# A change to a kernel

A Trainium2 kernel in raw Bass for eight cores. Each change is traced through the code before it is run; then its result is given, and at the end why.

## The inputs

From the reference program:

~~~python
kernel_name = 'mk_seq_preln_d1_jaxref_1024_35d2e1'
def setup_inputs(seed: int = 0):
    np.random.seed(seed)
    _w = jnp.asarray
    def _L0_attn_setup():
        import jax, jax.numpy as jnp
        import numpy as np
        EMBED = 1024
        N_HEAD = 16
        HEAD_DIM = EMBED // N_HEAD
        key = jax.random.key(seed)
        ks = jax.random.split(key, 9)
        def xavier(k, shape, fan_in, fan_out):
            bound = float(np.sqrt(6.0 / (fan_in + fan_out)))
            return jax.random.uniform(k, shape, jnp.float32, -bound, bound)
        x = jax.random.normal(ks[0], (4, 2048, EMBED), jnp.float32)
        wq = xavier(ks[1], (N_HEAD, EMBED, HEAD_DIM), EMBED, HEAD_DIM)
        wk = xavier(ks[2], (N_HEAD, EMBED, HEAD_DIM), EMBED, HEAD_DIM)
        wv = xavier(ks[3], (N_HEAD, EMBED, HEAD_DIM), EMBED, HEAD_DIM)
        bq = jnp.zeros((N_HEAD, 1, HEAD_DIM), jnp.float32)
        bk = jnp.zeros((N_HEAD, 1, HEAD_DIM), jnp.float32)
        bv = jnp.zeros((N_HEAD, 1, HEAD_DIM), jnp.float32)
        bnd = 1.0 / float(np.sqrt(EMBED))
        wo = jax.random.uniform(ks[4], (EMBED, EMBED), jnp.float32, -bnd, bnd)
        bo = jax.random.uniform(ks[5], (EMBED,), jnp.float32, -bnd, bnd)
        return {'x': x, 'wq': wq, 'bq': bq, 'wk': wk, 'bk': bk, 'wv': wv, 'bv': bv, 'wo': wo, 'bo': bo}
    _L0_attn_in = _L0_attn_setup()
    def _L0_ffn_setup():
        import jax, jax.numpy as jnp
        import numpy as np
        D_IN, D_HID = (1024, 4096)
        def _ternary(key, shape):
            return jax.random.randint(key, shape, -1, 2).astype(jnp.float32)
        def _tlin(x, w, s):
            return jnp.einsum('bsi,oi->bso', x, w) * s
        key = jax.random.key(seed)
        ks = jax.random.split(key, 12)
        inv = lambda fan: 1.0 / np.sqrt(fan).astype(np.float32)
        return {'x': jax.random.normal(ks[0], (4, 2048, D_IN), dtype=jnp.float32), 'w1_w': _ternary(ks[1], (D_HID, D_IN)), 'w1_s': jax.random.uniform(ks[2], (D_HID,), dtype=jnp.float32) * inv(D_IN), 'w2_w': _ternary(ks[3], (D_HID, D_IN)), 'w2_s': jax.random.uniform(ks[4], (D_HID,), dtype=jnp.float32) * inv(D_IN), 'h1_w': _ternary(ks[5], (D_HID, D_HID)), 'h1_s': jax.random.uniform(ks[6], (D_HID,), dtype=jnp.float32) * inv(D_HID), 'h2_w': _ternary(ks[7], (D_HID, D_HID)), 'h2_s': jax.random.uniform(ks[8], (D_HID,), dtype=jnp.float32) * inv(D_HID), 'w3_w': _ternary(ks[9], (D_IN, D_HID)), 'w3_s': jax.random.uniform(ks[10], (D_IN,), dtype=jnp.float32) * inv(D_HID)}
    _L0_ffn_in = _L0_ffn_setup()
    _d = {
        "L0_attn_x": _L0_attn_in["x"],
        "L0_attn_wq": _L0_attn_in["wq"],
        "L0_attn_bq": _L0_attn_in["bq"],
        "L0_attn_wk": _L0_attn_in["wk"],
        "L0_attn_bk": _L0_attn_in["bk"],
        "L0_attn_wv": _L0_attn_in["wv"],
        "L0_attn_bv": _L0_attn_in["bv"],
        "L0_attn_wo": _L0_attn_in["wo"],
        "L0_attn_bo": _L0_attn_in["bo"],
        "L0_ffn_w1_w": _L0_ffn_in["w1_w"],
        "L0_ffn_w1_s": _L0_ffn_in["w1_s"],
        "L0_ffn_w2_w": _L0_ffn_in["w2_w"],
        "L0_ffn_w2_s": _L0_ffn_in["w2_s"],
        "L0_ffn_h1_w": _L0_ffn_in["h1_w"],
        "L0_ffn_h1_s": _L0_ffn_in["h1_s"],
        "L0_ffn_h2_w": _L0_ffn_in["h2_w"],
        "L0_ffn_h2_s": _L0_ffn_in["h2_s"],
        "L0_ffn_w3_w": _L0_ffn_in["w3_w"],
        "L0_ffn_w3_s": _L0_ffn_in["w3_s"],
    }
    _x0 = _d["L0_attn_x"]
    _d["L0_attn_x"] = jax.random.normal(jax.random.fold_in(jax.random.key(seed), 1), (8, 2048, 1024), dtype=_x0.dtype)
    del _x0
    return _d
~~~

## The kernel

This version passes the check below. Parts that the changes do not touch are left out, as marked.

~~~python
import numpy as np
from contextlib import ExitStack
import concourse.bass as bass
import concourse.mybir as mybir
from concourse.bass_utils import run_bass_kernel_spmd
F32 = mybir.dt.float32
BF16 = mybir.dt.bfloat16
AF = mybir.ActivationFunctionType
ALU = mybir.AluOpType
AX = mybir.AxisListType
B, S, D, H, E, HID = 8, 2048, 1024, 16, 64, 4096
KD = D // 128
KH = HID // 128
NPAIR = H // 2
TC = S // 128
# ... lines 16 to 18 left out
AR = {
# ... lines 20 to 28 left out
    "vt_sb":   (65536,  33280),
# ... lines 30 to 33 left out
    "pbuf":    (107392, 8192),
# ... lines 35 to 57 left out
    "act_bf":  (179200, 32768),
}
ARENA_SIZE = 211968
def build_nc():
# ... lines 62 to 94 left out
    s1_sb = nc.alloc_sbuf_tensor("s1_sb", [128, KH], F32)[:]
    s2_sb = nc.alloc_sbuf_tensor("s2_sb", [128, KH], F32)[:]
    sh1_sb = nc.alloc_sbuf_tensor("sh1_sb", [128, KH], F32)[:]
    sh2_sb = nc.alloc_sbuf_tensor("sh2_sb", [128, KH], F32)[:]
    s3_sb = nc.alloc_sbuf_tensor("s3_sb", [128, KD], F32)[:]
    arena_base = (nc.sbuf_base + 31) & ~31
    assert arena_base + ARENA_SIZE <= nc.sbuf_top, (
        f"arena overflow: base={arena_base} size={ARENA_SIZE} top={nc.sbuf_top}")
    def arena(name, shape, dtype, as_name=None):
        off, sz = AR[name]
        esz = 2 if dtype == BF16 else 4
        nbytes = int(np.prod(shape[1:])) * esz
        assert nbytes <= sz, (name, nbytes, sz)
        return nc.alloc_sbuf_tensor_at(as_name or name, shape, dtype,
                                       offset=arena_base + off)[:]
    ones_sb = arena("ones", [1, 128], F32)
    bvr_sb = arena("bvr", [1, 1024], F32)
    onescol_sb = arena("ones1", [128, 1], F32)
    onescol_bf = arena("ones2", [128, 1], BF16)
    bqs = arena("bqs", [128, 8], F32)
    bks = arena("bks", [128, 8], F32)
    cneg = arena("cneg", [128, NPAIR], F32)
    act_bf = arena("act_bf", [128, KD * S], BF16)
    xbuf = arena("xbuf", [128, KD * S], F32)
    xsq = arena("xsq", [128, 2 * S], F32)
    sqbf1 = arena("sqbf1", [128, 2 * S], BF16)
    rowbuf1 = arena("rowbuf1", [1, 2 * S], F32)
    wv_sb = arena("wvld", [128, 8192], BF16)
    wk_sb = arena("wkld", [128, 8192], BF16)
    wq_sb = arena("wqld", [128, 8192], BF16)
    q_sb = arena("q_sb", [128, NPAIR * S], BF16)
    k_sb = arena("k_sb", [128, NPAIR * S], BF16)
    vt_sb = arena("vt_sb", [128, TC * 16 * 65], BF16)
    bvrep_sb = arena("bvrep", [128, 1024], F32)
    q2buf = arena("q2buf", [128, S], BF16)
    crow = arena("crow", [1, 32], F32)
    denom_sb = arena("denom", [16, S], F32)
    selpair_sb = arena("selpair", [16, NPAIR * 128], F32)
    pbuf = arena("pbuf", [128, 2 * S], BF16)
    dtmp = arena("dtmp", [65, 2 * 1024], F32)
    wo_sb = arena("wo_sb", [128, 8192], BF16)
    attn_n = arena("attn_n", [128, NPAIR * S], BF16)
    x2buf = arena("x2buf", [128, KD * S], F32)
    rtile = arena("rtile", [16, S], F32)
    xrb = arena("xrb", [128, 2 * S], F32)
    xsq2 = arena("xsq2", [128, 2 * S], F32)
    sqbf2 = arena("sqbf2", [128, 2 * S], BF16)
    rowbuf2 = arena("rowbuf2", [1, 2 * S], F32)
    raw = arena("raw", [128, 2 * 8192], BF16)
    wsum = arena("wsum", [128, 5 * 2048], BF16)
    c1buf = arena("c1buf", [128, 512], F32)
    c2buf = arena("c2buf", [128, 512], F32)
    silu_t = [arena("c1buf", [128, 1024], BF16, "silu0"),
              arena("c2buf", [128, 1024], BF16, "silu1")]
    btile = arena("btile", [128, 2 * 1024], BF16)
    MOFF = [s * 16384 for s in range(7)] + [AR["act_bf"][0], AR["act_bf"][0] + 16384]
    mats = [nc.alloc_sbuf_tensor_at("mat%d" % s, [128, 8192], BF16,
                                    offset=arena_base + MOFF[s])[:] for s in range(9)]
    x2r = [nc.alloc_sbuf_tensor_at("x2r%d" % s, [128, 2048], F32,
                                   offset=arena_base + MOFF[s])[:] for s in range(9)]
    ostg = [nc.alloc_sbuf_tensor_at("ostg%d" % s, [128, 2048], F32,
                                    offset=arena_base + MOFF[s] + 8192)[:] for s in range(9)]
    n = {"v": 0, "sc": 0, "pe": 0, "exp": 0, "att": 0, "scx": 0, "dcp": 0}
    es = ExitStack()
    with es:
        s_x = es.enter_context(nc.semaphore("s_x"))
        s_const = es.enter_context(nc.semaphore("s_const"))
        s_wqkv = es.enter_context(nc.semaphore("s_wqkv"))
        s_small = es.enter_context(nc.semaphore("s_small"))
        s_v = es.enter_context(nc.semaphore("s_v"))
        s_sc = es.enter_context(nc.semaphore("s_sc"))
        s_pe = es.enter_context(nc.semaphore("s_pe"))
        s_exp = es.enter_context(nc.semaphore("s_exp"))
        s_att = es.enter_context(nc.semaphore("s_att"))
        s_scx = es.enter_context(nc.semaphore("s_scx"))
        s_dcp = es.enter_context(nc.semaphore("s_dcp"))
        s_xr0 = es.enter_context(nc.semaphore("s_xr0"))
        s_xr1 = es.enter_context(nc.semaphore("s_xr1"))
        s_x2st = es.enter_context(nc.semaphore("s_x2st"))
        s_dd0 = es.enter_context(nc.semaphore("s_dd0"))
        s_vt = es.enter_context(nc.semaphore("s_vt"))
        s_qk = es.enter_context(nc.semaphore("s_qk"))
        s_cg = es.enter_context(nc.semaphore("s_cg"))
        s_xe = es.enter_context(nc.semaphore("s_xe"))
        s_dd1 = es.enter_context(nc.semaphore("s_dd1"))
        sxr = [s_xr0, s_xr1]
        sdd = [s_dd0, s_dd1]
        def vop(v, meth, *a, **kw):
            v.wait_ge(s_v, n["v"])
            getattr(v, meth)(*a, **kw).then_inc(s_v, 1)
            n["v"] += 1
            return n["v"]
        def scop(sc, meth, *a, **kw):
            sc.wait_ge(s_sc, n["sc"])
            getattr(sc, meth)(*a, **kw).then_inc(s_sc, 1)
            n["sc"] += 1
            return n["sc"]
        def emit_layernorm(src, xsqb, sqbf, rowb, tag):
            rowm = rowb[0:1, 0:S]
            rowr = rowb[0:1, S:2 * S]
            rowt = xsqb[0:1, 0:S]
            rowu = xsqb[0:1, S:2 * S]
            with (
                nc.psum_tensor("ps_sx" + tag, [1, S], F32) as ps_sx,
                nc.psum_tensor("ps_sq" + tag, [1, S], F32) as ps_sq,
            ):
                with nc.Block() as blk:
                    pe0ln = n["pe"]
                    @blk.scalar
                    def _(sc):
                        for k in range(KD):
                            if k >= 2:
                                sc.wait_ge(s_pe, pe0ln + k - 1)
                            scop(sc, "activation", sqbf[:, (k % 2) * S:(k % 2) * S + S],
                                 src[:, k * S:(k + 1) * S], AF.Square)
                    sc0 = n["sc"] - KD
                    @blk.tensor
                    def _(t):
                        t.wait_ge(s_const, 32)
                        t.wait_ge(s_small, 16 * 10)
                        for k in range(KD):
                            for nn in range(4):
                                t.matmul(ps_sx[:, nn * 512:(nn + 1) * 512], onescol_sb,
                                         src[:, k * S + nn * 512: k * S + (nn + 1) * 512],
                                         start=(k == 0), stop=(k == KD - 1))
                            t.wait_ge(s_sc, sc0 + k + 1)
                            ins = None
                            for nn in range(4):
                                ins = t.matmul(
                                    ps_sq[:, nn * 512:(nn + 1) * 512], onescol_bf,
                                    sqbf[:, (k % 2) * S + nn * 512: (k % 2) * S + (nn + 1) * 512],
                                    start=(k == 0), stop=(k == KD - 1))
                            ins.then_inc(s_pe, 1)
                    n["pe"] += KD
                    @blk.vector
                    def _(v):
                        v.wait_ge(s_pe, n["pe"])
                        vop(v, "tensor_scalar_mul", rowm, ps_sx[:], 1.0 / D)
                        vop(v, "tensor_mul", rowu, rowm, rowm)
                        vop(v, "scalar_tensor_tensor", rowr, ps_sq[:], 1.0 / D,
                            rowu, ALU.mult, ALU.subtract)
                        vop(v, "tensor_scalar_add", rowu, rowr, LN_EPS)
                    @blk.scalar
                    def _(sc):
                        sc.wait_ge(s_v, n["v"])
                        scop(sc, "activation", rowt, rowu, AF.Ln)
                        scop(sc, "activation", rowt, rowt, AF.Exp, scale=-0.5)
                    @blk.vector
                    def _(v):
                        v.wait_ge(s_sc, n["sc"])
                        vop(v, "tensor_mul", rowr, rowt, rowt)
                        vop(v, "tensor_mul", rowr, rowr, rowu)
                        vop(v, "tensor_scalar", rowr, rowr, -0.5, 1.5,
                            ALU.mult, ALU.add)
                        vop(v, "tensor_mul", rowr, rowt, rowr)
            with (
                nc.psum_tensor("ps_mrep" + tag, [128, S], F32) as ps_mrep,
                nc.psum_tensor("ps_rrep" + tag, [128, S], F32) as ps_rrep,
            ):
                with nc.Block() as blk:
                    @blk.tensor
                    def _(t):
                        ins = None
                        for nn in range(4):
                            t.matmul(ps_mrep[:, nn * 512:(nn + 1) * 512], ones_sb,
                                     rowm[0:1, nn * 512:(nn + 1) * 512],
# ... lines 261 to 268 left out
                    def _(v):
                        v.wait_ge(s_pe, n["pe"])
                        for k in range(KD):
                            vop(v, "tensor_sub", xsqb[:, (k % 2) * S:(k % 2) * S + S],
                                src[:, k * S:(k + 1) * S], ps_mrep[:])
                            vop(v, "tensor_mul", act_bf[:, k * S:(k + 1) * S],
                                xsqb[:, (k % 2) * S:(k % 2) * S + S], ps_rrep[:])
        with nc.Block() as blk:
            @blk.gpsimd
            def _(g):
                g.dma_start(onescol_bf, onescol_c).then_inc(s_small, 16)
# ... lines 280 to 307 left out
        TQ = S // 4
        vt3 = vt_sb.rearrange("p (s e) -> p s e", e=65)
        ILIST = [(j, qq) for j in range(NPAIR) for qq in range(4)]
        NI = len(ILIST)
        exp0 = n["exp"]
        att0 = n["att"]
        scx0 = n["scx"]
        dcp0 = n["dcp"]
# ... lines 316 to 321 left out
                def _(v):
                    vop(v, "memset", vt3[:, :, 64:65], 1.0)
                @blk.tensor
                def _(t):
                    t.wait_ge(s_small, 16 * 10)
                    ins = None
                    for nn in range(2):
                        ins = t.matmul(ps_bv[:, nn * 512:(nn + 1) * 512], ones_sb,
                                       bvr_sb[0:1, nn * 512:(nn + 1) * 512],
                                       start=True, stop=True)
                    ins.then_inc(s_pe, 1)
                n["pe"] += 1
                @blk.vector
                def _(v):
                    v.wait_ge(s_pe, n["pe"])
                    vop(v, "tensor_copy", bvrep_sb, ps_bv[:])
        with (
            nc.psum_tensor("ps_sc", [128, 2 * 1024], F32) as ps_sc_g,
            nc.psum_tensor("ps_aE", [65, TQ], F32) as ps_aE_g,
            nc.psum_tensor("ps_aO", [65, TQ], F32) as ps_aO_g,
            nc.psum_tensor("ps_x", [128, 1024], F32) as ps_x_g,
        ):
            ps_sc = ps_sc_g[:]
            ps_aE = ps_aE_g[:]
            ps_aO = ps_aO_g[:]
            ps_x = ps_x_g[:]
            xu = {"n": 0, "xe": 0}
            dtmp_vals = {}
            proj_pe = {}
            vch_pe = {}
            s2q_val = [None] * (NPAIR + 1)
            s2k_val = [None] * (NPAIR + 1)
            pe_knrm = [0] * (NPAIR + 1)
            pe_crep = [0] * (NPAIR + 1)
            def pe_use_slot(t):
                if xu["n"] > 0:
                    t.wait_ge(s_xe, xu["n"])
            def emit_proj(t, j, which, hh):
                wsb = wq_sb if which == "q" else wk_sb
                pe_use_slot(t)
                ins = None
                for k in range(KD):
                    for nn in range(2):
                        ins = t.matmul(
                            ps_x[:, nn * 512:(nn + 1) * 512],
                            wsb[:, j * 1024 + k * 128: j * 1024 + (k + 1) * 128],
                            act_bf[:, k * S + hh * 1024 + nn * 512: k * S + hh * 1024 + (nn + 1) * 512],
                            start=(k == 0), stop=(k == KD - 1))
                ins.then_inc(s_pe, 1)
                n["pe"] += 1
                xu["n"] += 1
                proj_pe[(j, which, hh)] = n["pe"]
            def emit_vchunk(t, c):
                pe_use_slot(t)
                ins = None
                for k in range(KD):
                    for nn in range(2):
                        ins = t.matmul(
                            ps_x[:, nn * 512:(nn + 1) * 512],
                            act_bf[:, k * S + c * 128: k * S + (c + 1) * 128],
                            wv_sb[:, k * 1024 + nn * 512: k * 1024 + (nn + 1) * 512],
                            start=(k == 0), stop=(k == KD - 1))
                ins.then_inc(s_pe, 1)
                n["pe"] += 1
                xu["n"] += 1
                vch_pe[c] = n["pe"]
            def emit_scores(t, I, c):
                j, qq = ILIST[I]
                if c == 0 and qq == 0:
                    t.wait_ge(s_qk, j + 1)
                wv_ = exp0 + I * TC + c - 1
                if wv_ > 0:
                    t.wait_ge(s_exp, wv_)
                bufo = (c % 2) * 1024
                ins = None
                for hh in range(2):
                    p0 = hh * 64
                    ins = t.matmul(
                        ps_sc[:, bufo + hh * TQ: bufo + (hh + 1) * TQ],
                        k_sb[p0:p0 + 64, j * S + c * 128: j * S + (c + 1) * 128],
# ... lines 402 to 427 stand in the diff
            with nc.Block() as blk:
                def emit_evac_one(v, j, w, hh):
                    v.wait_ge(s_pe, proj_pe[(j, w, hh)])
                    dst = q_sb if w == "q" else k_sb
                    bias = bqs if w == "q" else bks
                    v.wait_ge(s_v, n["v"])
                    v.tensor_scalar(
                        dst[:, j * S + hh * 1024: j * S + (hh + 1) * 1024],
                        ps_x[:], QS, bias[:, j:j + 1],
                        ALU.mult, ALU.add).then_inc(s_xe, 1)
                    xu["xe"] += 1
                def emit_qk_tail(v, j):
                    v.wait_ge(s_xe, xu["xe"])
                    if j >= 1:
                        v.wait_ge(s_qk, j)
                    v.wait_ge(s_v, n["v"])
                    v.tensor_copy(fence_qk, k_sb[0:1, j * S: j * S + 1]).then_inc(s_qk, 1)
                    if j >= 1:
                        v.wait_ge(s_pe, pe_knrm[j - 1])
                    s2q_val[j] = vop(v, "tensor_mul", q2buf,
                                     q_sb[:, j * S:(j + 1) * S],
                                     q_sb[:, j * S:(j + 1) * S])
                def emit_norm(t, j, th, sval):
                    t.wait_ge(s_v, sval)
                    pe_use_slot(t)
                    ins = None
                    for nn in range(2):
                        ins = t.matmul(
                            ps_x[0:1, nn * 512:(nn + 1) * 512], onescol_bf,
                            q2buf[:, th * 1024 + nn * 512: th * 1024 + (nn + 1) * 512],
                            start=True, stop=True)
                    ins.then_inc(s_pe, 1)
                    n["pe"] += 1
                    xu["n"] += 1
                    return n["pe"]
                def v_reduce(v, pe_val, col):
                    v.wait_ge(s_pe, pe_val)
                    v.wait_ge(s_xe, xu["xe"])
                    v.wait_ge(s_v, n["v"])
                    v.reduce_max(crow[0:1, col:col + 1], ps_x[0:1, 0:1024],
                                 axis=AX.X).then_inc(s_xe, 1)
                    xu["xe"] += 1
                def emit_crep_T(t, j):
                    t.wait_ge(s_v, cscale_val[j])
                    pe_use_slot(t)
                    t.matmul(ps_x[:, 0:1], ones_sb, crow[0:1, 4:5],
                             start=True, stop=True).then_inc(s_pe, 1)
                    n["pe"] += 1
                    xu["n"] += 1
                    pe_crep[j] = n["pe"]
                def emit_cneg_V(v, j):
                    v.wait_ge(s_pe, pe_crep[j])
                    v.wait_ge(s_xe, xu["xe"])
                    v.wait_ge(s_v, n["v"])
                    v.tensor_copy(cneg[:, j:j + 1],
                                  ps_x[:, 0:1]).then_inc(s_xe, 1)
                    xu["xe"] += 1
                    v.wait_ge(s_xe, xu["xe"])
                    if j >= 1:
                        v.wait_ge(s_cg, j)
                    v.wait_ge(s_v, n["v"])
                    v.tensor_copy(fence_cg, cneg[0:1, j:j + 1]).then_inc(s_cg, 1)
                qn_pe = {}
                kn_pe = {}
                cscale_val = [None] * (NPAIR + 1)
                def c_qn_V(v, j):
                    v_reduce(v, qn_pe[(j, 0)], 9)
                    v_reduce(v, qn_pe[(j, 1)], 10)
                    v.wait_ge(s_xe, xu["xe"])
                    vop(v, "tensor_max", crow[0:1, 5:6],
                        crow[0:1, 9:10], crow[0:1, 10:11])
                    v.wait_ge(s_pe, qn_pe[(j, 1)])
                    s2k_val[j] = vop(v, "tensor_mul", q2buf,
                                     k_sb[:, j * S:(j + 1) * S],
                                     k_sb[:, j * S:(j + 1) * S])
                def c_kn_V(v, j):
                    v_reduce(v, kn_pe[(j, 0)], 9)
                    v_reduce(v, kn_pe[(j, 1)], 10)
                    v.wait_ge(s_xe, xu["xe"])
                    vop(v, "tensor_max", crow[0:1, 6:7],
                        crow[0:1, 9:10], crow[0:1, 10:11])
                    if j >= 1:
                        v.wait_ge(s_pe, pe_crep[j - 1])
                    vop(v, "tensor_add", crow[0:1, 4:5],
                        crow[0:1, 5:6], crow[0:1, 6:7])
                    cscale_val[j] = vop(v, "tensor_scalar_mul", crow[0:1, 4:5],
                                        crow[0:1, 4:5], -0.505)
                @blk.tensor
                def _(t):
                    t.wait_ge(s_wqkv, 16 * 3)
                    for w, hh in (("q", 0), ("q", 1), ("k", 0), ("k", 1)):
                        emit_proj(t, 0, w, hh)
                @blk.vector
                def _(v):
                    for w, hh in (("q", 0), ("q", 1), ("k", 0), ("k", 1)):
                        emit_evac_one(v, 0, w, hh)
                    emit_qk_tail(v, 0)
                @blk.tensor
                def _(t):
                    qn_pe[(0, 0)] = emit_norm(t, 0, 0, s2q_val[0])
                    qn_pe[(0, 1)] = emit_norm(t, 0, 1, s2q_val[0])
                @blk.vector
                def _(v):
                    c_qn_V(v, 0)
                @blk.tensor
                def _(t):
                    kn_pe[(0, 0)] = emit_norm(t, 0, 0, s2k_val[0])
                    kn_pe[(0, 1)] = emit_norm(t, 0, 1, s2k_val[0])
                    pe_knrm[0] = n["pe"]
                @blk.vector
                def _(v):
                    c_kn_V(v, 0)
                @blk.tensor
                def _(t):
                    emit_crep_T(t, 0)
                @blk.vector
                def _(v):
                    emit_cneg_V(v, 0)
                for j in range(NPAIR):
                    I0 = 4 * j
                    jn = j + 1
                    have_next = jn < NPAIR
                    if j == NPAIR - 1:
                        @blk.gpsimd
                        def _(g):
                            g.wait_ge(s_pe, proj_pe[(NPAIR - 1, "k", 1)])
                            g.dma_start(wo_sb, wo_d).then_inc(s_wqkv, 16)
                    for qq in range(4):
                        I = I0 + qq
                        @blk.tensor
                        def _(t, j=j, qq=qq, I=I, jn=jn, have_next=have_next):
                            side = {}
                            if qq == 0 and have_next:
                                ppos = (2, 6, 10, 14) if j == 0 else (0, 4, 8, 12)
                                for gi, (w, hh) in enumerate(
                                        (("q", 0), ("q", 1), ("k", 0), ("k", 1))):
                                    side.setdefault(ppos[gi], []).append(
                                        ("proj", jn, w, hh))
                                if j == 0:
                                    for c in range(TC):
                                        side.setdefault(c, []).insert(0, ("v", c))
                            elif qq == 1 and have_next:
                                side[1] = [("qn", jn, 0)]
                                side[3] = [("qn", jn, 1)]
                            elif qq == 2 and have_next:
                                side[1] = [("kn", jn, 0)]
                                side[3] = [("kn", jn, 1)]
                            elif qq == 3 and have_next:
# ... lines 576 to 585 stand in the diff
                                        emit_vchunk(t, item[1])
                                    elif kind == "proj":
                                        emit_proj(t, item[1], item[2], item[3])
                                    elif kind == "qn":
                                        qn_pe[(item[1], item[2])] = emit_norm(
                                            t, item[1], item[2], s2q_val[item[1]])
                                    elif kind == "kn":
                                        kn_pe[(item[1], item[2])] = emit_norm(
                                            t, item[1], item[2], s2k_val[item[1]])
                                        if item[2] == 1:
                                            pe_knrm[item[1]] = n["pe"]
# ... lines 597 to 604 stand in the diff
                                if j == 0:
                                    ppos = {2: ("q", 0), 6: ("q", 1),
                                            10: ("k", 0), 14: ("k", 1)}
                                    for c in range(TC):
                                        v.wait_ge(s_pe, vch_pe[c])
                                        v.wait_ge(s_v, n["v"])
                                        v.tensor_add(
                                            vt3[:, c * 16:(c + 1) * 16, 0:64],
                                            ps_x[:].rearrange("p (h e) -> p h e", e=64),
                                            bvrep_sb.rearrange("p (h e) -> p h e", e=64)
                                        ).then_inc(s_xe, 1)
                                        xu["xe"] += 1
                                        v.wait_ge(s_xe, xu["xe"])
                                        if c >= 1:
                                            v.wait_ge(s_vt, c)
                                        v.wait_ge(s_v, n["v"])
                                        v.tensor_copy(
                                            fence_vt,
                                            vt_sb[0:1, c * 16 * 65: c * 16 * 65 + 1]
                                        ).then_inc(s_vt, 1)
                                        if c in ppos:
                                            w, hh = ppos[c]
                                            emit_evac_one(v, jn, w, hh)
                                elif have_next:
                                    for w, hh in (("q", 0), ("q", 1),
                                                  ("k", 0), ("k", 1)):
                                        emit_evac_one(v, jn, w, hh)
                                if have_next:
                                    emit_qk_tail(v, jn)
                            elif qq == 1 and have_next:
                                c_qn_V(v, jn)
                            elif qq == 2 and have_next:
                                c_kn_V(v, jn)
                            elif qq == 3 and have_next:
                                emit_cneg_V(v, jn)
                            jj, qqq = ILIST[I]
                            v.wait_ge(s_att, att0 + (I + 1) * TC)
                            for kk, ps_a in ((2 * I, ps_aE), (2 * I + 1, ps_aO)):
                                if kk >= 2:
                                    v.wait_ge(sdd[kk % 2], 16 * (kk // 2))
                                dtmp_vals[kk] = vop(
                                    v, "tensor_copy",
                                    dtmp[64:65, (kk % 2) * 1024:(kk % 2) * 1024 + TQ],
                                    ps_a[64:65, :])
                            vop(v, "tensor_copy",
                                q_sb[0:64, jj * S + qqq * TQ: jj * S + (qqq + 1) * TQ],
                                ps_aE[0:64, :])
                            v.wait_ge(s_v, n["v"])
                            v.tensor_copy(
                                q_sb[64:128, jj * S + qqq * TQ: jj * S + (qqq + 1) * TQ],
                                ps_aO[0:64, :]).then_inc(s_dcp, 1)
                            n["dcp"] += 1
                    @blk.scalar
                    def _(sc, j=j, I0=I0):
                        for qq in range(4):
                            I = I0 + qq
                            for c in range(TC):
                                if qq == 0 and c == 0:
                                    sc.wait_ge(s_cg, j + 1)
                                sc.wait_ge(s_scx, scx0 + I * TC + c + 1)
                                wv_ = att0 + I * TC + c - 3
                                if wv_ > 0:
                                    sc.wait_ge(s_att, wv_)
                                sc.activation(
                                    pbuf[:, (c % 4) * 1024:(c % 4) * 1024 + 1024],
                                    ps_sc[:, (c % 2) * 1024:(c % 2) * 1024 + 1024],
                                    AF.Exp,
                                    bias=cneg[:, j:j + 1]).then_inc(s_exp, 1)
                    @blk.sync
                    def _(sy, j=j, I0=I0):
                        if j == 0:
                            sy.wait_ge(s_vt, TC)
                            sy.dma_start(selpair_sb, selpair_c).then_inc(s_const, 16)
                        for qq in range(4):
                            I = I0 + qq
                            jj, qqq = ILIST[I]
                            for kk, row in ((2 * I, 2 * jj), (2 * I + 1, 2 * jj + 1)):
                                sy.wait_ge(s_v, dtmp_vals[kk])
                                if kk >= 2:
                                    sy.wait_ge(sdd[kk % 2], 16 * (kk // 2))
                                sy.dma_start(
                                    denom_sb[row:row + 1, qqq * TQ:(qqq + 1) * TQ],
                                    dtmp[64:65, (kk % 2) * 1024:(kk % 2) * 1024 + TQ]
# ... lines 688 to 720 left out
        with nc.psum_tensor("ps_sxb", [1, S], F32) as ps_sxb:
# ... lines 722 to 788 left out
            with nc.psum_tensor("ps_sqb", [1, S], F32) as ps_sqb:
                with nc.Block() as blk:
# ... lines 791 to 799 left out
                    def _(t):
                        for k in range(KD):
                            t.wait_ge(s_sc, sq1 + k + 1)
                            ins = None
                            for nn in range(4):
                                ins = t.matmul(ps_sqb[:, nn * 512:(nn + 1) * 512],
                                               onescol_bf,
# ... lines 807 to 863 left out
        for lay, hf, ins_, fr, nxt, gb in stages:
            if lay in ("h1", "h2"):
                psrc += [(lay, i, i + NP) for i in range(NP)]
            elif lay == "w3":
# ... lines 868 to 883 left out
        for nm in ("w1", "w2", "m5", "m2", "m3", "m4", "m1", "m6", "m7",
# ... lines 885 to 890 left out
            sem[nm] = es.enter_context(nc.semaphore("f_" + nm))
        with nc.psum_tensor("ps_f", [128, 4096], F32) as ps_f:
# ... lines 893 to 898 left out
            with nc.Block() as blk:
# ... lines 900 to 904 left out
                def _(g):
# ... lines 906 to 928 left out
                    def wtile(hf, idx):
                        c, second = idx // 2, idx % 2
# ... lines 931 to 934 left out
                        g.dma_start(wslot(idx), (w2_d if second else w1_d)[m]
# ... lines 936 to 960 left out
                def _(sy):
                    sy.wait_ge(s_v, vnh[1])
                    sy.dma_start(xn1d, mats[8]).then_inc(sem["xsp"], 16)
                    for lay, hf, mi, fr, nxt, gb in stages:
# ... lines 965 to 982 left out
                        elif lay == "w3":
# ... lines 984 to 1008 left out
                def _(t):
# ... lines 1010 to 1031 left out
                    for lay, hf, mi, fr, nxt, gb in stages:
                        if lay == "w12":
                            for q in range(2 * NP):
# ... lines 1035 to 1042 left out
                                for second in range(2):
                                    idx = 2 * c + second
                                    t.wait_ge(sem["wl%d" % (idx % 4)], 16 * (idx // 4 + 1))
                                    if c >= 2:
                                        t.wait_ge(sem["gate" if second else "silu"], c - 1)
                                    wt = wslot(idx)
                                    ins = None
                                    for k in range(KD):
                                        for nn in range(2):
                                            ins = t.matmul(
                                                half(c, second)[:, nn * 512:(nn + 1) * 512],
# ... lines 1054 to 1056 left out
                                    ins.then_inc(sem["w2" if second else "w1"], 1)
# ... lines 1058 to 1110 left out
                def _(sc):
                    sc.wait_ge(s_x2st, 16 * KD)
                    for lay, hf, mi, fr, nxt, gb in stages:
# ... lines 1114 to 1126 left out
                        for i in range(NP3 if lay == "w3" else NP):
# ... lines 1128 to 1142 left out
                            elif i == 0:
                                sc.wait_ge(sem["sp0"], 16 * 8 * lb)
                            elif i == 1:
# ... lines 1146 to 1346 left out
    ins = inputs
# ... lines 1348 to 1401 left out
~~~

## The check

Each version is built for the chip and then run in the instruction-level simulator with its race detector on. The run must end, and the outputs must be finite and agree with the reference within bounds. A version can fail by a data race, a semaphore race, a deadlock, NaN or inf, wrong values, a read of memory that it has not written, or a refusal by the build. The simulator fills memory that was never written with NaN and refuses most reads of bytes that still belong to an earlier tile.

## Change 1, to the kernel above

~~~diff
--- before.py
+++ after.py
@@ -402,26 +402,30 @@
                         q_sb[p0:p0 + 64, j * S + qq * TQ: j * S + (qq + 1) * TQ],
                         start=True, stop=True)
                 ins.then_inc(s_scx, 1)
-            def emit_att(t, I, c, exp_wait=False):
+            def emit_round(t, a, second):
+                I, c = a // TC, a % TC
                 j, qq = ILIST[I]
-                if exp_wait:
-                    t.wait_ge(s_exp, exp0 + I * TC + c + 1)
-                if c == 0 and I >= 1:
-                    t.wait_ge(s_dcp, dcp0 + I)
-                if I == 0:
-                    t.wait_ge(s_vt, c + 1)
-                elif I == 1 and c == 0:
-                    t.wait_ge(s_vt, TC)
+                if not second:
+                    t.wait_ge(s_exp, exp0 + a + 1)
+                    if c == 0 and I >= 1:
+                        t.wait_ge(s_dcp, dcp0 + I)
+                    if I == 0:
+                        t.wait_ge(s_vt, c + 1)
+                    elif I == 1 and c == 0:
+                        t.wait_ge(s_vt, TC)
                 sb = (c % 4) * 1024
+                swap = (a % 2) ^ (1 if second else 0)
                 ins = None
-                for hh, ps_a in ((0, ps_aE), (1, ps_aO)):
+                for p0 in (0, 64):
+                    hh = (p0 // 64) ^ swap
                     vslot = (c * 16 + 2 * j + hh) * 65
                     ins = t.matmul(
-                        ps_a[:, :],
-                        vt_sb[:, vslot: vslot + 65],
-                        pbuf[:, sb + hh * TQ: sb + (hh + 1) * TQ],
-                        start=(c == 0), stop=(c == TC - 1))
-                ins.then_inc(s_att, 1)
+                        (ps_aE, ps_aO)[hh][:, :],
+                        vt_sb[p0:p0 + 64, vslot: vslot + 65],
+                        pbuf[p0:p0 + 64, sb + hh * TQ: sb + (hh + 1) * TQ],
+                        start=(c == 0 and not second), stop=(c == TC - 1 and second))
+                if second:
+                    ins.then_inc(s_att, 1)
             n["scx"] += NI * TC
             n["att"] += NI * TC
             n["exp"] += NI * TC
@@ -576,10 +580,11 @@
                                 side[1] = [("cr", jn)]
                             for c in range(TC):
                                 emit_scores(t, I, c)
-                                if c <= 1 and I >= 1:
-                                    emit_att(t, I - 1, TC - 2 + c)
-                                if c >= 2:
-                                    emit_att(t, I, c - 2)
+                                it = I * TC + c
+                                if it >= 3:
+                                    emit_round(t, it - 3, True)
+                                if it >= 2:
+                                    emit_round(t, it - 2, False)
                                 for item in side.get(c, ()):
                                     kind = item[0]
                                     if kind == "v":
@@ -597,8 +602,17 @@
                                     else:
                                         emit_crep_T(t, item[1])
                             if I == NI - 1:
-                                emit_att(t, I, TC - 2, exp_wait=True)
-                                emit_att(t, I, TC - 1, exp_wait=True)
+                                last = NI * TC - 1
+                                emit_round(t, last - 2, True)
+                                emit_round(t, last - 1, False)
+                                t.wait_ge(s_exp, exp0 + last + 1)
+                                t.matmul(ps_x[0:1, 0:512], onescol_bf, act_bf[:, 0:512],
+                                         start=True, stop=True)
+                                emit_round(t, last - 1, True)
+                                emit_round(t, last, False)
+                                t.matmul(ps_x[0:1, 0:512], onescol_bf, act_bf[:, 0:512],
+                                         start=True, stop=True)
+                                emit_round(t, last, True)
                         @blk.vector
                         def _(v, j=j, qq=qq, I=I, jn=jn, have_next=have_next):
                             if qq == 0:
~~~

### Trace

**Step 1. Hunks in order.**
- Hunk 1: `emit_att` becomes `emit_round(t, a, second)`. Each chunk's value product is split into two rounds of two K=64 matmuls (partitions 0–63 and 64–127 of `vt_sb` and `pbuf`), writing `ps_aE` and `ps_aO`. It alters `start`/`stop`, the waits on `s_exp`, `s_dcp`, `s_vt`, and the `s_att` increment, which now comes only from the second round.
- Hunk 2: at chunk `it`, scores are followed by the second round of `it-3`, then the first round of `it-2`.
- Hunk 3: the tail gets five rounds, one `s_exp` wait and two matmuls into `ps_x[0:1, 0:512]` that read `onescol_bf` and `act_bf[:, 0:512]`.

**Step 2. Does each head get both partition halves exactly once?**
`swap = (a % 2) ^ (1 if second else 0)` and `hh = (p0 // 64) ^ swap`.
- a=0 first: p0=0 to E, p0=64 to O. a=0 second: p0=0 to O, p0=64 to E.
- a=1 first: p0=0 to O, p0=64 to E. a=1 second: p0=0 to E, p0=64 to O.

Every head therefore sums partitions 0–63 and 64–127 once per chunk. `vslot` and the `pbuf` column both follow `hh`, so weights and probabilities match.

**Step 3. Accumulation flags.**
`start=(c == 0 and not second)`: each of the two matmuls of the first round at c=0 starts its own bank, since `ps_aE` and `ps_aO` are [65, 512] fp32, 2 KiB each. The PSUM total is 4+1+1+2 = 8 banks, so no bank is shared. The second round at c=0 carries no start and adds onto set bits. Both halves write the same 65 partitions and 512 columns, so quadrant rounding touches the same bits. `stop` is on the second round of c=15, the last write of the group.

**Step 4. Is every chunk issued once, in order?**
it=2: first(0). it=3: second(0), first(1). it=16 (I=1, c=0): second(13), first(14). it=18: second(15), first(16). At it=1023: second(1020), first(1021). Tail with last=1023: second(1021), first(1022), second(1022), first(1023), second(1023). That gives 1024 second rounds, hence 1024 increments of `s_att`, equal to `NI * TC` = 32·16.

**Step 5. Exponent and probability buffers.**
First(a) waits `exp0 + a + 1`, and the second round follows it on the same queue. In the tail, first(1022) waits for 1023 and the inserted wait asks for 1024; both are reachable.

Could `s_att` now come too late for ScalarE? Exp(it) waits for `att0 + it - 3`, which means second(it-4). That is issued in trip it-1, before scores(it), and exp(it) needs scores(it) anyway. Scores(it) wait for `s_exp` ≥ it-1. For it=4: exp(4) needs second(0), issued at it=3; that needs exp(0) only. No circle arises, and `pbuf` slot c%4 is overwritten only after both rounds have read it. The increment sits on the last of two matmuls, and the Trainium skill's TensorE page says matmuls start and finish in program order, so it covers the other row tile too.

**Step 6. The `s_dcp` wait at a group change.**
At it=18, second(15) brings `s_att` to 16, then first(16) waits for `s_dcp` ≥ 1. VectorE waits for `att0 + 16`, copies the sums, then increments. The order second before first in the trip is what prevents a deadlock here.

Group completion has moved from c=1 to c=2. Does a side item at c=0 or 1 need VectorE work that lies after that group's copies?
- qq=0, j≥1: projection at c=0 waits for the cneg evacuation, which VectorE does before its wait on `s_att`.
- qq=1: `qn` at c=1 waits for `s2q_val`, made in `emit_qk_tail` before the qq=0 attention wait. The next use is at c=3, after c=2.
- qq=2: `kn` at c=1 needs `s2k_val`, made in `c_qn_V`, ahead of that group's wait.
- qq=3: `cr` at c=1 needs `cscale_val` from `c_kn_V`, likewise ahead.

All of them are available, so the later completion does not hang.

**Step 7. `s_vt`.**
First(a) for I=0 waits for a+1. V chunk a is a side item of trip a, two trips earlier. First(15) runs in trip 17 and waits for 16. I=1, c=0 waits for `TC`. The fence on VectorE comes after `s_xe` confirms the add, over all partitions.

**Step 8. Two row tiles, one bank.**
The Trainium skill's PSUM page says different row tiles may not write one bank at the same time. Within a round the two tiles write different banks. Second(a) and first(a+1) are adjacent; swap of second(a) is (a%2)^1, which equals (a+1)%2, so the tile-to-bank map is unchanged there.

The map flips only between first(a) and second(a). Between those stand scores(a+3), with matmuls of 512 columns on both row tiles into other banks, plus any side items. Row tile 0 must stream its scores before writing the bank that row tile 64 wrote earlier, and row tile 64 has its own scores in between. With matmuls starting and finishing in order, about one full stream (213 ns warm) separates the two writes; the drain is about 128 cycles. In the tail no scores remain, and the two K=128 matmuls, which occupy all rows, take their place between first(1022)/second(1022) and first(1023)/second(1023). Between first(1021) in trip 1023 and second(1021) in the tail, neither scores nor a filler is visible.

**Step 9. Correction to step 8's last sentence.**
First(1021) is issued in trip it=1023, after scores(1023). Then the tail begins with second(1021) = `emit_round(t, last - 2, True)`. `side` is empty for j=7. So first(1021) is followed directly by second(1021) with the map flipped: a=1021 odd, first: p0=0 to O, p0=64 to E; second: p0=0 to E, p0=64 to O. No wait stands between them, since second rounds skip all waits.

Streams: first p0=0→O and p0=64→E overlap; then p0=0→E is issued as soon as row tile 0 is free. Row tile 64 started a few ns after row tile 0, so its stream into E can still be writing when row tile 0 starts on E, certainly within its last columns and drain. Next p0=64→O follows row tile 0's write to O by the same few ns. In-order completion does not rule out overlap, because row tiles run concurrently by a few ns of start difference. The fillers show the author separated only the later two flips.

**Step 10. The filler matmuls.**
Operands: bf16 [128,1] and [128,512], output one bank of `ps_x`; legal. The last `ps_x` read is cneg of j=7; then `fence_cg`, `s_cg` ≥ 8, exp, and `s_exp` order it before the filler. `act_bf` is still the normalised input unless `wo_sb`, loaded by DMA after the last projection, lies on it; that offset is in the omitted `AR` lines.

**Step 11. Weighing.**
Ordering, counts and sums close. The open fault is the unseparated flip at first(1021)/second(1021): two row tiles on one bank at once, forecast as a PSUM bank conflict. How finely the simulator resolves a few ns between row tiles is the main doubt; next is the unseen place of `wo_sb`, which would also be a race.

Verdict before the run: it fails with a data race (chance of passing: 36 in 100).

### Result

The version failed with a data race.

~~~text
PsumBankConflict: PSUM bank conflict (core 0): PE WRITE(ps_aE) and the earlier PE WRITE(ps_aE) both use PSUM bank 4, partitions 0-31, and nothing orders them: the earlier instruction is PE instruction #225 and engine PE is only synchronized with PE instructions through #219. PSUM collision: two Tensor Engine matmuls from different row tiles (stationary operands at SBUF partitions 64 and 0, tiling mode 64x128) write the same PSUM bank quadrant (partitions 0-64 and 0-64) without ordering. The PE array runs different row tiles of one tiling mode concurrently; on trn2 this is NRT error 1004 (PSUM_COLLISION) at 4 or more fp32 columns per matmul and silently wrong sums at 1-2 columns.
Prior Instruction I-636 :  PE Matmult out=[dt.float32@ps_aE_set:[[512, 65], [1, 512]]] in=[dt.bfloat16@pbuf_66_set+263168:[[4096, 64], [1, 512]], dt.bfloat16@vt_sb_60_set+1066000:[[16640, 64], [1, 65]]] start_tensor_calc=False stop_tensor_calc=False tile_size=(64, 128) tile_position=(64, 0) 
Current Instruction I-657 :  PE Matmult out=[dt.float32@ps_aE_set:[[512, 65], [1, 512]]] in=[dt.bfloat16@pbuf_66_set+1024:[[4096, 64], [1, 512]], dt.bfloat16@vt_sb_60_set+1040:[[16640, 64], [1, 65]]] start_tensor_calc=False stop_tensor_calc=False tile_size=(64, 128) tile_position=(0, 0) 
~~~

## Trying a fix

Steps 8 and 9 saw the map flip but expected the clash only in the tail; the message names chunk 1. I-636 reads `pbuf` and `vt_sb` from partition 64: it is `first(1)`, `p0=64`, into `ps_aE`. I-657 is `second(1)`, `p0=0`, into the same bank. Value chunk 3 and scores(4) lie between, yet intervening matmuls create no ordering for the checker. The `s_xe` wait before value chunk 3 proves only value chunk 2 complete, through #219; scores(3), `second(0)` and `first(1)` take #220 to #225. The `swap` line set this off at every chunk. A repair must make each second round wait for its first round's completion. Inside `emit_round` that covers all trips and the tail, where the two filler matmuls make the same slip and can go.

~~~diff
--- before.py
+++ after.py
@@ -178,4 +178,5 @@
         s_xe = es.enter_context(nc.semaphore("s_xe"))
         s_dd1 = es.enter_context(nc.semaphore("s_dd1"))
+        s_rnd = es.enter_context(nc.semaphore("s_rnd"))
         sxr = [s_xr0, s_xr1]
         sdd = [s_dd0, s_dd1]
@@ -415,4 +416,6 @@
                         t.wait_ge(s_vt, TC)
                 sb = (c % 4) * 1024
+                if second:
+                    t.wait_ge(s_rnd, a + 1)
                 swap = (a % 2) ^ (1 if second else 0)
                 ins = None
@@ -425,6 +428,5 @@
                         pbuf[p0:p0 + 64, sb + hh * TQ: sb + (hh + 1) * TQ],
                         start=(c == 0 and not second), stop=(c == TC - 1 and second))
-                if second:
-                    ins.then_inc(s_att, 1)
+                ins.then_inc(s_att if second else s_rnd, 1)
             n["scx"] += NI * TC
             n["att"] += NI * TC
@@ -607,10 +609,6 @@
                                 emit_round(t, last - 1, False)
                                 t.wait_ge(s_exp, exp0 + last + 1)
-                                t.matmul(ps_x[0:1, 0:512], onescol_bf, act_bf[:, 0:512],
-                                         start=True, stop=True)
                                 emit_round(t, last - 1, True)
                                 emit_round(t, last, False)
-                                t.matmul(ps_x[0:1, 0:512], onescol_bf, act_bf[:, 0:512],
-                                         start=True, stop=True)
                                 emit_round(t, last, True)
                         @blk.vector
~~~

Each first round raises `s_rnd` on its last matmul, which also covers the earlier one; `second(a)` waits for `a + 1`, already issued on the same queue, so no circle arises. `second(a)` and `first(a+1)` keep each bank on one row tile. `s_att` still gains 512 counts. The new risks are one more semaphore and whether the detector accepts a TensorE wait on its own completion; the vector helpers use that pattern. A fault hidden in left-out lines remains possible but unlikely. Chance of passing: 88 in 100.

The patched version passed the check.

The run confirms the completion wait on `s_rnd` for the check; the patched version was not run on a chip. It cures the fault and gives up any overlap of a second round with its first. "proves only value chunk 2 complete" is false: trip 2 also emits projection `("q", 0)` after it, and value chunk 3 waits for that evacuation too. "The `swap` line set this off at every chunk" is false as well: the map flips at every chunk, but in trip 2 the projection waits for the evacuation of value chunk 2, which was issued after `first(0)`, so `first(0)` is complete before `second(0)`. The projections in trips 6, 10 and 14 of the first group do the same for chunks 4, 8 and 12. The `s_exp` wait kept in the tail repeats the one in the last first round. Dropping the fillers was not tested alone.

## Why change 1 failed

Two row tiles of one tiling mode may not write one bank quadrant without order between them, as the message states and the Trainium skill's PSUM page has it. Work issued in between is no such order for the checker; a completion wait is. Before change 1 the value product used all 128 partitions, so there was one row tile.

For the chip most pairs stay unclear, but the tail's first(509) and second(509) are adjacent.

The trace in hindsight. The forecast of a bank conflict was right, and steps 8 and 9 named the rule, but the pair was wrong. Step 8 let scores separate the rounds: "about one full stream (213 ns warm) separates the two writes". The checker reported exactly such a pair.

Step 4 is false: "1024 increments of `s_att`, equal to `NI * TC` = 32·16". The product is 512 and `last` is 511. Steps 5, 8, 9 and 11 inherit this: 1023 and 1024 are 511 and 512; 1022 is 510 and 1021 is 509.

Step 5's "that needs exp(0) only" omits `s_vt` ≥ 1, and scores(3), ahead of second(0) in the queue, wait for exp(1); still no circle arises.

Step 9's tail pair was not reported, since the check stopped earlier; the patched version orders it by `s_rnd`. Step 10's doubt rested on left-out `AR` lines; the patched version drops the fillers, so it stays unsettled.

To carry over. When different row tiles of one tiling mode write one PSUM bank quadrant, as where a K=128 accumulation is split into row tiles that swap banks between rounds, look for a completion wait or an explicit drain between their writes; intervening matmuls do not satisfy this checker.
